# A change to a kernel

A Trainium2 kernel in raw Bass. Each change is traced through the code before it is run; then its result is given, and at the end why.

## The inputs

From the reference program:

~~~python
kernel_name = 'mk_xattn_ffn_d1_seqx_r2_e8ff2b'
~~~

The reference program's inputs, by name, type and shape:

~~~text
x: float32 [2, 2048, 512]
ctx_768: float32 [2, 77, 384]
L0_xattn_Wq: float32 [512, 1024]
L0_xattn_Wk: float32 [384, 1024]
L0_xattn_Wv: float32 [384, 1024]
L0_xattn_Wout: float32 [1024, 512]
L0_xattn_bout: float32 [512]
L0_ffn_W_r: float32 [512, 512]
L0_ffn_W_k: float32 [512, 512]
L0_ffn_W_v: float32 [512, 512]
L0_ffn_mu_r: float32 [512]
L0_ffn_mu_k: float32 [512]
~~~

## The kernel

This version passes the check below. Parts that the changes do not touch are left out, as marked.

~~~python
from contextlib import ExitStack
import concourse.bass as bass
from concourse import mybir
F32 = mybir.dt.float32
F32R = mybir.dt.float32r
ALU = mybir.AluOpType
ACT = mybir.ActivationFunctionType
X = mybir.AxisListType.X
P = 128
Q = 32
HEADS = 8
STRETCH = 1.5
EPS = 1e-5
BANK = 512
def xattn_ffn(nc, x, ctx_768, Wq, Wk, Wv, Wout, bout, W_r, W_k, W_v, mu_r, mu_k, out):
    batches, seq, D = x.shape
    C = ctx_768.shape[2]
    J = ctx_768.shape[0] * ctx_768.shape[1]
    inner = Wq.shape[1]
    DH = inner // HEADS
    assert DH == P and D == 4 * P and C % P == 0 and P < J < 2 * P
    DC = D // P
    CC = C // P
    TILES = batches * seq // P
    GROUP = 4
    GROUPS = TILES // GROUP
    GROUPS_PER_BATCH = seq // P // GROUP
    HPB = BANK // J
    HEAD_BANKS = [(b, min(b + HPB, HEADS)) for b in range(0, HEADS, HPB)]
    assert len(HEAD_BANKS) == 3 and GROUPS_PER_BATCH == 4
    SCALE = float(DH) ** -0.5
    HJ = HEADS * J
    QK = 2 * J
    FULL = QK // Q
    REST = QK - FULL * Q
    BLOCKS = FULL + 2
    WIDE = BLOCKS * Q
# ... lines 38 to 40 left out
    HIGH_ROWS = ONE1 + 1 - (FULL + 1) * Q
    SPLIT = J // Q
    FIRST = J - SPLIT * Q
    assert 0 < FIRST < Q and Q - REST < REST
    P_GROUPS = [(0, 4), (4, 8), (8, BLOCKS)]
    EARLY = HEAD_BANKS[1][1]
# ... lines 47 to 50 left out
    x_dram = nc.dram_tensor("x_rows", (TILES * P, D), F32, kind="Internal").ap()
    p_dram = nc.dram_tensor("prob_rows", (TILES * P, 4 * WIDE), F32, kind="Internal").ap()
    act_dram = nc.dram_tensor("square_rows", (TILES * P, D), F32, kind="Internal").ap()
    x2_dram = nc.dram_tensor("x2_rows", (TILES * P, D), F32, kind="Internal").ap()
    with ExitStack() as stack:
        base = -(-nc.sbuf_base // 64) * 64
        cursor = [base]
        def size_of(shape):
            n = 4
            for s in shape[1:]:
                n *= s
            return -(-n // 32) * 32
        def sb(name, shape, dt=F32, at=None):
            offset = cursor[0] if at is None else at
            if at is None:
                cursor[0] += size_of(shape)
            assert offset + size_of(shape) <= nc.sbuf_top, (name, offset, size_of(shape), nc.sbuf_top)
            return nc.alloc_sbuf_tensor_at(name, shape, dt, offset=offset)
# ... lines 69 to 81 left out
        normed = sb("normed", [P, D])
        normed2 = sb("normed2", [P, D])
        handed = sb("handed", [P, D])
        xT_hi = sb("xT_hi", [P, DC, P], F32R)
        at_xT = cursor[0]
        xT = sb("xT", [P, DC, P])
        xT_lo = sb("xT_lo", [P, DC, P], F32R, at=at_xT)
# ... lines 89 to 100 left out
        mixed, mixed_hi, mixed_lo = {}, {}, {}
# ... lines 102 to 107 left out
        act_handed = sb("act_handed", [P, D])
        at_actT = cursor[0]
        actT = sb("actT", [P, DC, P])
        act_lo = sb("act_lo", [P, DC, P], F32R, at=at_actT)
        act_hi = sb("act_hi", [P, DC, P], F32R)
# ... lines 113 to 116 left out
        xn2T = sb("xn2T", [P, DC, P + 1])
# ... lines 118 to 166 left out
        def bank(name):
            return stack.enter_context(nc.psum_tensor(name, [P, BANK], F32))
        S = [bank(f"scores{i}") for i in range(3)]
        T = [bank(f"ffn{i}") for i in range(3)]
        O = bank("attended")
        XB = bank("spare")
        def sem(name):
            return stack.enter_context(nc.semaphore(name))
# ... lines 175 to 201 left out
        xn_stored, xn_handed = sem("xn_stored"), sem("xn_handed")
        x_turned, xT_hi_ready, xT_ready = sem("x_turned"), sem("xT_hi_ready"), sem("xT_ready")
# ... lines 204 to 213 left out
        xn2_stored, xn2_handed, xn2T_ready = sem("xn2_stored"), sem("xn2_handed"), sem("xn2T_ready")
# ... lines 215 to 220 left out
        act_stored, act_landed, act_turned, act_hi_ready, act_split = (
            sem("act_stored"), sem("act_landed"), sem("act_turned"), sem("act_hi_ready"), sem("act_split"))
# ... lines 223 to 226 left out
        def begun(n):
            return not isinstance(n, int) or n >= 0
        def is_tile(t):
            return not isinstance(t, int) or 0 <= t < TILES
        def turned_by_pe(t):
            return isinstance(t, int) and t < 2
        def is_last(t):
            return isinstance(t, int) and t == TILES - 1
        def place(g, s):
            return 4 * g + s
        def comes_in_steps(t):
            return is_tile(t) and not (isinstance(t, int) and t < 6)
        def turns(eng, step):
            with eng.Fori(1, GROUPS - 1) as g:
                for s in range(GROUP):
                    step(g, s)
            for s in range(GROUP):
                step(GROUPS - 1, s)
            step(GROUPS, 0)
        def x_view(rows):
            return rows[:].rearrange("p (c k) -> p c k", k=P)
        def in_quarters(rows):
            return rows[:].rearrange("p (c q i) -> p c q i", q=4, i=Q)
        def by_quarter(rows):
            return rows[:].rearrange("p (q c i) -> p c q i", q=4, i=Q)
        def head_columns(h):
            return h // 2, slice((h % 2) * J, (h % 2 + 1) * J)
        def score_banks(t):
            return T if isinstance(t, int) and t == 1 else S
        WQ_BANKS = T + [XB]
        A_BANKS = [S, T]
        V_BANKS = [XB, T[0], T[1]]
        B_BANKS = [S[0], S[1], S[2], XB]
        LAST_BANKS = [XB, S[2]]
        block = stack.enter_context(nc.Block())
        @block.sync
        def _(sp):
            wq_rows = Wq.rearrange("(c p) n -> p c n", p=P)
            def load_rows(dst, src, loaded):
                sp.dma_start(dst[:], src.rearrange("(c p) n -> p c n", p=P)).then_inc(loaded, 16)
            def load_x_in(i):
                sp.dma_start(x_in[i][:], xt[i * P:(i + 1) * P, :]).then_inc(x_loaded[i], 16)
# ... lines 269 to 279 left out
            def load_quarters(w, src):
                rows = src.rearrange("(b i) (q k) -> q i b k", i=Q, q=4)
                for q in range(4):
                    sp.dma_start(raw_w[w][q * Q:(q + 1) * Q, :, :], rows[q]).then_inc(ffn_loaded[w], 16)
# ... lines 284 to 288 left out
            def load_bias():
                sp.wait_ge(bias_cleared, 1)
                bias = bout.rearrange("(a d) -> a d", a=1)
                for row in (ONE1 % Q, ONE2 % Q):
                    sp.dma_start(bias_rows[row:row + 1, :], bias).then_inc(bias_loaded, 16)
            def store_x(t):
                sp.wait_ge(xn_ready, t + 1)
                sp.dma_start(x_dram[bass.ds(t * P, P), :], normed[:]).then_inc(xn_stored, 16)
            def hand(dram, t, landed, to=handed):
                rows = dram[bass.ds(t * P, P), :].rearrange("(r i) (q k) -> q i r k", i=Q, q=4)
                for q in range(4):
                    sp.dma_start(to[q * Q:(q + 1) * Q, :].rearrange("i (r k) -> i r k", r=4), rows[q]
                                 ).then_inc(landed, 16)
            def hand_x(t):
                sp.wait_ge(xn_stored, 16 * (t - 1))
                if begun(t - 5):
                    sp.wait_ge(xn2T_ready, 1 if isinstance(t, int) and t == 5 else t - 3)
                elif begun(t - 3):
                    sp.wait_ge(x_turned, t)
                hand(x_dram, t, xn_handed)
            def store_probs(t):
                sp.wait_ge(probs_ready, t + 1)
                sp.dma_start(p_dram[bass.ds(t * P, P), :], probs[:].rearrange("p q k -> p (q k)")
                             ).then_inc(probs_stored, 16)
            def hand_probs(t):
                sp.wait_ge(probs_stored, 16 * (t + 1))
                if begun(t - 1):
                    sp.wait_ge(probs_turned, t)
                rows = p_dram[bass.ds(t * P, P), :].rearrange("(r i) (q k) -> q i r k", i=Q, q=4)
                for q in range(4):
                    sp.dma_start(probs_handed[q * Q:(q + 1) * Q, :, :], rows[q]).then_inc(probs_landed, 16)
            def store_x2(t):
                sp.wait_ge(xn2_ready, t + 1)
                sp.dma_start(x2_dram[bass.ds(t * P, P), :], normed2[:]).then_inc(xn2_stored, 16)
            def hand_x2(t):
                sp.wait_ge(xn2_stored, 16 * (t + 1))
                if not begun(t - 3):
                    sp.wait_ge(x_turned, 5 if t == 0 else 6)
                    if begun(t - 2):
                        sp.wait_ge(xn2T_ready, t)
                elif is_tile(t + 3):
                    sp.wait_ge(x_turned, t + 4)
                else:
                    sp.wait_ge(xn2T_ready, t)
                hand(x2_dram, t, xn2_handed)
            def store_squares(t):
                sp.wait_ge(square_ready, t + 1)
                sp.dma_start(act_dram[bass.ds(t * P, P), :], act[:]).then_inc(act_stored, 16)
            def hand_squares(t):
                sp.wait_ge(act_stored, 16 * (t + 1))
                if begun(t - 1):
                    sp.wait_ge(act_turned, t)
                hand(act_dram, t, act_landed, act_handed)
            def load_x(t, slot):
                sp.wait_ge(x2_ready, t - 3)
                sp.dma_start(x_in[slot][:], xt[bass.ds(t * P, P), :]).then_inc(x_loaded[slot], 16)
            def store(t, slot):
                sp.wait_ge(out_ready, t + 1)
                sp.dma_start(yt[bass.ds(t * P, P), :], x2[slot][:]).then_inc(stored[slot], 16)
            def store_last():
                rows = yt[(TILES - 1) * P:TILES * P, :]
                for i in range(2):
                    cols = slice(i * D // 2, (i + 1) * D // 2)
                    sp.wait_ge(last_ready, i + 1)
                    sp.dma_start(rows[:, cols], x2[3][:, cols]).then_inc(stored[3], 16)
            def step(g, s):
                t = place(g, s)
                if comes_in_steps(t + 3):
                    store_x(t + 3)
                store(t - 3, (s + 1) % 4)
                if comes_in_steps(t + 3):
                    hand_x(t + 3)
                if is_tile(t + 4):
                    load_x(t + 4, s)
                if is_tile(t + 2):
                    store_probs(t + 2)
                if is_tile(t - 1) and not is_last(t - 1):
                    store_squares(t - 1)
                if is_tile(t) and not is_last(t):
                    store_x2(t)
                if is_tile(t - 1) and not is_last(t - 1):
                    hand_squares(t - 1)
                if is_tile(t) and not is_last(t):
                    hand_x2(t)
                if is_tile(t + 2):
                    hand_probs(t + 2)
            load_bias()
            store_x(2)
            hand_x(2)
# ... lines 378 to 396 left out
            hand_x2(0)
            store_x(5)
            load_x(4, 0)
            store_probs(3)
            load_x(5, 1)
            hand_x(5)
            store_x2(1)
            hand_probs(3)
            hand_x2(1)
            load_x(6, 2)
            store_probs(4)
            store_squares(0)
            store_x2(2)
            hand_probs(4)
            hand_squares(0)
            hand_x2(2)
            store_x(6)
            store_squares(1)
            hand_x(6)
            hand_squares(1)
            store_probs(5)
            load_x(7, 3)
            hand_probs(5)
            store_x2(3)
            store(0, 0)
            hand_x2(3)
# ... lines 423 to 430 left out
        def _(te):
            def three_passes(psum, left, right, first, last):
                te.matmul(psum, left[0], right[0], start=first, stop=False)
                te.matmul(psum, left[0], right[1], start=False, stop=False)
                return te.matmul(psum, left[1], right[0], start=False, stop=last)
            def turn_x(t):
                te.wait_ge(xn_ready, t + 1)
                if begun(t - 1):
                    te.wait_ge(xT_ready, t)
                rows = normed2 if t else normed
                for c in range(DC):
                    last = te.transpose(O[:, c * P:(c + 1) * P], rows[:, c * P:(c + 1) * P], identity[:])
                last.then_inc(x_turned, 1)
            def scores(t):
                te.wait_ge(xT_ready, t + 1)
# ... lines 446 to 480 left out
            def ffn_rows(bank, parts, weights, meanwhile=None):
                for c in range(DC):
                    rows = tuple(p[:, c, :] for p in parts)
                    last = three_passes(bank[:], rows, tuple(w[:, c, :] for w in weights), c == 0, c == DC - 1)
                    if c == 0 and meanwhile:
                        meanwhile()
                return last
            def key_rows(t):
                if begun(t - 1):
                    te.wait_ge(relu_ready, t)
                else:
                    te.wait_ge(W_ready, DC)
                te.wait_ge(mixed_split["k"], t + 1)
                ffn_rows(T[1], (mixed_hi["k"], mixed_lo["k"]), WT["k"]).then_inc(k_done, 1)
            def gate_rows(t, meanwhile=None):
                if begun(t - 1):
                    te.wait_ge(gate_ready, t)
                else:
                    te.wait_ge(W_ready, 2 * DC)
                te.wait_ge(mixed_split["r"], t + 1)
                ffn_rows(T[0], (mixed_hi["r"], mixed_lo["r"]), WT["r"], meanwhile).then_inc(r_done, 1)
            def value_rows(t):
                if begun(t - 1):
                    te.wait_ge(gated, t)
                else:
                    te.wait_ge(W_ready, 3 * DC)
                te.wait_ge(act_split, t + 1)
                ffn_rows(T[2], (act_hi, act_lo), WT["v"]).then_inc(kv_done, 1)
            def turn_last_x2():
                te.wait_ge(xn2_ready, TILES)
                te.wait_ge(exp_done, 3 * TILES)
                for c in range(DC):
                    last = te.transpose(S[0][:, c * P:(c + 1) * P], normed2[:, c * P:(c + 1) * P], identity[:])
                last.then_inc(last_turned, 1)
            def turn_last_squares():
                te.wait_ge(square_ready, TILES)
                for c in range(DC):
                    last = te.transpose(S[1][:, c * P:(c + 1) * P], normed[:, c * P:(c + 1) * P], identity[:])
                last.then_inc(act_turned, 1)
            def last_value_rows():
                te.wait_ge(act_split, TILES)
                for i, bank in enumerate(LAST_BANKS):
                    cols = slice(i * D // 2, (i + 1) * D // 2)
                    for c in range(DC):
                        last = three_passes(bank[:, 0:D // 2], (act_hi[:, c, :], act_lo[:, c, :]),
                                            tuple(w[:, c, cols] for w in WT["v"]), c == 0, c == DC - 1)
                    last.then_inc(last_done, 1)
            def step(g, s):
                t = place(g, s)
                if is_tile(t + 2):
                    scores(t + 2)
                if is_tile(t):
                    attend(t)
                if is_last(t):
                    value_rows(t - 3)
                key_rows(t - 1)
                gate_rows(t - 1, turn_last_x2 if is_last(t) else None)
                if is_last(t - 1):
                    turn_last_squares()
                if not is_last(t + 1):
                    value_rows(t - 2)
                if is_last(t - 1):
                    last_value_rows()
# ... lines 544 to 565 left out
            def keep_busy(n):
                for _ in range(n):
                    te.matmul(T[0][:, 0:P], normed[:, 0:P], normed[:, 0:P], start=True, stop=True)
# ... lines 569 to 651 left out
        def _(act_e):
            copy = nc.scalar.copy
            def x_norm(t, slot):
                act_e.wait_ge(shift1_ready, t + 1)
                if begun(t - 3):
                    act_e.wait_ge(xn_stored, 16 * (t - 2))
                elif begun(t - 2):
                    act_e.wait_ge(x_turned, 1)
                to = x_view((normed, normed2)[t]) if turned_by_pe(t) else by_quarter(normed)
                rows = x_in[slot] if slot is not None else x_early[t - 4]
                rows = x_view(rows) if turned_by_pe(t) else in_quarters(rows)
                nc.scalar.activation(to, rows, ACT.Identity, bias=shift1[:], scale=rstd1[:]).then_inc(xn_ready, 1)
            def x2_norm(t, slot):
                act_e.wait_ge(shift2_ready, t + 1)
                if begun(t - 1):
                    act_e.wait_ge(xn2_stored, 16 * t)
                else:
                    act_e.wait_ge(x_turned, 2)
                to = in_quarters(normed2) if is_last(t) else normed2[:]
                rows = by_quarter(x2[slot]) if is_last(t) else x2[slot][:]
                nc.scalar.activation(to, rows, ACT.Identity, bias=shift2[:], scale=rstd2[:]).then_inc(xn2_ready, 1)
            def x_hi(t):
                act_e.wait_ge(x_turned, t + 1)
                if begun(t - 2):
                    act_e.wait_ge(scores_done, 3 * t)
                copy((x1T[0] if isinstance(t, int) and t == 1 else xT_hi)[:], x_view(O) if turned_by_pe(t) else xT[:]).then_inc(xT_hi_ready, 1)
            def exponentials(t, b):
                h0, h1 = HEAD_BANKS[b]
                if b == 0:
                    if begun(t - 1):
                        act_e.wait_ge(probs_stored, 16 * t)
                act_e.wait_ge(max_ready, 3 * t + b + 1)
                for h in range(h0, h1):
                    q, cols = head_columns(h)
                    last = nc.scalar.activation(probs[:, q, cols], score_banks(t)[b][:, (h - h0) * J:(h - h0 + 1) * J],
                                                ACT.Exp, bias=neg_max[:, h:h + 1], accum_out=row_sum[:, h:h + 1])
                last.then_inc(exp_done, 1)
            def normalise_early(t):
                act_e.wait_ge(inv_ready, 2 * t + 1)
                for h in range(EARLY):
                    q, cols = head_columns(h)
                    last = nc.scalar.mul(probs[:, q, cols], probs[:, q, cols], inv_sum[:, h:h + 1])
                last.then_inc(normalised_early, 1)
            def pack_hi(t):
                act_e.wait_ge(normalised_early, t + 1)
                act_e.wait_ge(normalised_late, t + 1)
                rest = probs[:, :, FULL * Q:QK]
                copy(probs_high[:, :, HIGH1:HIGH1 + REST], rest)
                copy(probs_high[:, :, HIGH2:HIGH2 + REST], rest).then_inc(high_ready, 1)
            def probs_hi(t, g):
                c0, c1 = P_GROUPS[g]
                if g == 0:
                    act_e.wait_ge(probs_turned, t + 1)
                    if begun(t - 1):
                        act_e.wait_ge(attended, t)
                copy(pT_hi[:, c0:c1, :], pT[:, c0:c1, :]).then_inc(pT_hi_ready, 1)
            def mixed_high(w, t):
                act_e.wait_ge(mixed_ready[w], t + 1)
                copy(mixed_hi[w][:], mixed[w][:]).then_inc(mixed_hi_ready[w], 1)
            def squares_hi(t):
                act_e.wait_ge(act_turned, t + 1)
                if begun(t - 1):
                    act_e.wait_ge(kv_done, t)
                copy(act_hi[:], x_view(S[1]) if is_last(t) else actT[:]).then_inc(act_hi_ready, 1)
            def squares(t):
                act_e.wait_ge(k_done, t + 1)
                if is_last(t):
                    act_e.wait_ge(xn_stored, 16 * (TILES - 2))
                if begun(t - 1):
                    act_e.wait_ge(act_stored, 16 * t)
                nc.scalar.activation(act[:], T[1][:], ACT.Relu).then_inc(relu_ready, 1)
                act_e.wait_ge(relu_ready, t + 1)
                to, rows = (in_quarters(normed), by_quarter(act)) if is_last(t) else (act[:], act[:])
                nc.scalar.activation(to, rows, ACT.Square).then_inc(square_ready, 1)
            def open_gate(t, half):
                act_e.wait_ge(r_done, t + 1)
                if begun(t - 2):
                    act_e.wait_ge(out_ready, t - 1)
                nc.scalar.activation(gate[half][:], T[0][:], ACT.Tanh, scale=0.5).then_inc(gate_ready, 1)
            def weights_hi(w):
                for c in range(DC):
                    act_e.wait_ge(W_turned, 3 * DC if w == "k" else DC * "krv".index(w) + DC)
                    if w == "v":
                        nc.scalar.mul(WT[w][0][:, c, :], turned_w[w][:, c, :], 0.5).then_inc(W_hi_ready, 1)
                    else:
                        copy(WT[w][0][:, c, :], turned_w[w][:, c, :]).then_inc(W_hi_ready, 1)
            def values_hi(c):
                act_e.wait_ge(B_done, c + 1)
                bank = B_BANKS[c % len(B_BANKS)]
                if c < FULL:
                    copy(B_hi[:, c, :], bank[:]).then_inc(B_hi_ready, 1)
                else:
                    copy(B_packed[:, 0, :], bank[:]).then_inc(packed_ready, 1)
            def packed_values_hi():
                act_e.wait_ge(packed_rows_ready, 1)
                copy(packed_high[:], packed_rows[:]).then_inc(packed_hi_ready, 1)
            def step(g, s):
                t = place(g, s)
                if comes_in_steps(t + 3):
                    x_norm(t + 3, (s + 3) % 4)
                if not is_last(t) and not is_last(t - 1):
                    squares_hi(t - 2)
                if is_tile(t + 2):
                    exponentials(t + 2, 0)
                mixed_high("k", t - 1)
                if is_tile(t + 2):
                    exponentials(t + 2, 1)
                mixed_high("r", t - 1)
                if is_tile(t + 2):
                    exponentials(t + 2, 2)
                    normalise_early(t + 2)
                if is_tile(t + 3):
                    x_hi(t + 3)
                if is_tile(t + 2):
                    pack_hi(t + 2)
                if is_last(t):
                    x2_norm(t, s)
                if is_last(t) or is_last(t - 1):
                    squares_hi(t - 2)
                squares(t - 1)
                if is_tile(t) and not is_last(t):
                    x2_norm(t, s)
                if is_tile(t + 1):
                    for i in range(3):
                        probs_hi(t + 1, i)
                open_gate(t - 1, (s + 1) % 2)
                if is_last(t - 1):
                    squares_hi(t - 1)
            nc.scalar.dma_start(ctx1[:], ctx_rows[P:J, :]).then_inc(ctx_loaded, 16)
            act_e.wait_ge(ctxT_turned, 1)
            copy(ctxT[:], XB[:, 0:CC * J].rearrange("p (c j) -> p c j", j=J)).then_inc(ctxT_ready, 1)
            for b, (h0, h1) in enumerate(HEAD_BANKS):
                act_e.wait_ge(keys_shifted, b + 1)
# ... lines 785 to 788 left out
            for h in range(1, HEADS, 2):
                act_e.wait_ge(wq_turned, h + 1)
                copy(wqT[:, h, :], WQ_BANKS[h % len(WQ_BANKS)][:]).then_inc(wqT_odd_ready, 1)
            for c in range(DC):
                for b, (h0, h1) in enumerate(HEAD_BANKS):
                    act_e.wait_ge(A_done, 3 * c + b + 1)
                    copy(A_hi[:, c, h0 * J:h1 * J], A_BANKS[c % 2][b][:, 0:(h1 - h0) * J]).then_inc(A_hi_ready, 1)
                if c == 0:
                    x_norm(0, 0)
# ... lines 798 to 853 left out
            pack_hi(4)
            squares(0)
            x2_norm(2, 2)
            for i in range(3):
                probs_hi(3, i)
            mixed_high("k", 1)
            open_gate(0, 0)
            mixed_high("r", 1)
            x_norm(6, 2)
            for b in range(2):
                exponentials(5, b)
            squares_hi(0)
            exponentials(5, 2)
            normalise_early(5)
            squares(1)
            x_hi(6)
            pack_hi(5)
            mixed_high("k", 2)
            open_gate(1, 1)
            mixed_high("r", 2)
            squares_hi(1)
# ... lines 875 to 881 left out
        def _(dve):
            v = nc.vector
            def low_part(dst, value, hi):
                return v.tensor_tensor(dst, value, hi.bitcast(F32), ALU.subtract)
            def statistics(rows, raw, stats, raw_ready, stats_ready, t):
                v.bn_stats(raw[:], rows[:]).then_inc(raw_ready, 1)
                dve.wait_ge(raw_ready, t + 1)
                dve.nop(nofuse=True)
                v.bn_aggr(stats[:], raw[:]).then_inc(stats_ready, 1)
            def x_statistics(t, slot, loads):
                if slot is None:
                    dve.wait_ge(early_loaded[t - 4], 16)
                else:
                    dve.wait_ge(x_loaded[slot], 16 * loads)
                if begun(t - 1):
                    dve.wait_ge(shift1_ready, t)
                statistics(x_in[slot] if slot is not None else x_early[t - 4], raw1, stats1, raw1_ready, stats1_ready, t)
            def turn_blocks(dst, src, width):
                blocks = "p (r k i) -> p r k i"
                return v.transpose(dst.rearrange("p k (r i) -> p r k i", i=Q),
                                   src.rearrange(blocks, r=4, k=width, i=Q))
            def x_turn(t):
                dve.wait_ge(xn_handed, 64 * (t - 1))
                dve.wait_ge(scores_done, 3 * t)
                turn_blocks(xT[:], handed[:], DC).then_inc(x_turned, 1)
            def x_lo(t):
                dve.wait_ge(xT_hi_ready, t + 1)
                hi, lo = x1T if isinstance(t, int) and t == 1 else (xT_hi, xT_lo)
                low_part(lo[:], x_view(O) if turned_by_pe(t) else xT[:], hi[:]).then_inc(xT_ready, 1)
            def x2_turn(t):
                if begun(t - 1):
                    dve.wait_ge(halo_kept, t)
                    dve.wait_ge(mixed_ready["r"], t)
                if is_last(t):
                    dve.wait_ge(last_turned, 1)
                    v.tensor_copy(xn2T[:, :, 1:P + 1], x_view(S[0])).then_inc(xn2T_ready, 1)
                    return
                dve.wait_ge(xn2_handed, 64 * (t + 1))
                turn_blocks(xn2T[:, :, 1:P + 1], handed[:], DC).then_inc(xn2T_ready, 1)
            def squares_turn(t):
                dve.wait_ge(act_landed, 64 * (t + 1))
                if begun(t - 1):
                    dve.wait_ge(kv_done, t)
                turn_blocks(actT[:], act_handed[:], DC).then_inc(act_turned, 1)
            def squares_lo(t):
                dve.wait_ge(act_hi_ready, t + 1)
                low_part(act_lo[:], x_view(S[1]) if is_last(t) else actT[:], act_hi[:]).then_inc(act_split, 1)
            def probs_turn(t):
                dve.wait_ge(probs_landed, 64 * (t + 1))
                if begun(t - 1):
                    dve.wait_ge(attended, t)
                else:
                    dve.wait_ge(packed_rows_ready, 1)
                turn_blocks(pT[:], probs_handed[:].rearrange("p r k -> p (r k)"), BLOCKS).then_inc(probs_turned, 1)
            def probs_lo(t, g):
                c0, c1 = P_GROUPS[g]
                c1 = min(c1, FULL)
                dve.wait_ge(pT_hi_ready, 3 * t + g + 1)
                low_part(pT_lo[:, c0:c1, :], pT[:, c0:c1, :], pT_hi[:, c0:c1, :]).then_inc(pT_ready, 1)
            def maxima(t, b):
                h0, h1 = HEAD_BANKS[b]
                dve.wait_ge(scores_done, 3 * t + b + 1)
                v.tensor_reduce(neg_max[:, h0:h1], score_banks(t)[b][:, 0:(h1 - h0) * J].rearrange("p (h j) -> p h j", j=J),
                                X, ALU.max, negate=True).then_inc(max_ready, 1)
            def inverse_early(t):
                dve.wait_ge(exp_done, 3 * t + 2)
                if begun(t - 1):
                    dve.wait_ge(normalised_early, t)
                v.reciprocal(inv_sum[:, 0:EARLY], row_sum[:, 0:EARLY]).then_inc(inv_ready, 1)
            def normalise_late(t):
                dve.wait_ge(exp_done, 3 * t + 3)
                v.reciprocal(inv_sum[:, EARLY:HEADS], row_sum[:, EARLY:HEADS]).then_inc(inv_ready, 1)
                dve.wait_ge(inv_ready, 2 * t + 2)
                heads = probs[:, EARLY // 2, 0:QK].rearrange("p (h j) -> p h j", j=J)
                scale = inv_sum[:, EARLY:HEADS].unsqueeze(2).to_broadcast([P, HEADS - EARLY, J])
                v.tensor_tensor(heads, heads, scale, ALU.mult).then_inc(normalised_late, 1)
            def pack_lo(t):
                dve.wait_ge(high_ready, t + 1)
                rest = probs[:, :, FULL * Q:QK]
                low_part(rest, rest, probs_high[:, :, HIGH1:HIGH1 + REST]).then_inc(probs_ready, 1)
            def add_x(t, g, slot):
                dve.wait_ge(attended, t + 1)
                if begun(t - 4):
                    dve.wait_ge(stored[slot], 16 * g)
                    dve.wait_ge(x_loaded[slot], 16 * g + 16)
                v.tensor_tensor(x2[slot][:], O[:], x_in[slot][:], ALU.add).then_inc(x2_ready, 1)
                dve.wait_ge(x2_ready, t + 1)
                if begun(t - 1):
                    dve.wait_ge(shift2_ready, t)
                statistics(x2[slot], raw2, stats2, raw2_ready, stats2_ready, t)
            def mix_change(t):
                dve.wait_ge(xn2T_ready, t + 1)
                if begun(t - 1):
                    dve.wait_ge(halo_ready, t)
                else:
                    dve.wait_ge(halo_zeroed, 1)
                v.tensor_tensor(delta[:], xn2T[:, :, 1:P + 1], xn2T[:, :, 0:P], ALU.subtract).then_inc(delta_ready, 1)
            def mix(w, t):
                dve.wait_ge(delta_ready, t + 1)
                if begun(t - 1):
                    dve.wait_ge(r_done if w == "r" else k_done, t)
                for c in range(DC):
                    last = v.scalar_tensor_tensor(out=mixed[w][:, c, :], in0=delta[:, c, :], scalar=mu[w][:, c:c + 1],
                                                  in1=xn2T[:, c, 0:P], op0=ALU.mult, op1=ALU.add)
                last.then_inc(mixed_ready[w], 1)
            def mixed_low(w, t):
                dve.wait_ge(mixed_hi_ready[w], t + 1)
                low_part(mixed_lo[w][:], mixed[w][:], mixed_hi[w][:]).then_inc(mixed_split[w], 1)
            def open_values(t, half):
                dve.wait_ge(gate_ready, t + 1)
                dve.wait_ge(kv_done, t + 1)
                v.scalar_tensor_tensor(out=gate[half][:], in0=gate[half][:], scalar=1.0, in1=T[2][:],
                                       op0=ALU.add, op1=ALU.mult).then_inc(gated, 1)
            def last_rows():
                dve.wait_ge(gate_ready, TILES)
                for i, bank in enumerate(LAST_BANKS):
                    cols = slice(i * D // 2, (i + 1) * D // 2)
                    dve.wait_ge(last_done, i + 1)
                    v.scalar_tensor_tensor(out=gate[1][:, cols], in0=gate[1][:, cols], scalar=1.0,
                                           in1=bank[:, 0:D // 2], op0=ALU.add, op1=ALU.mult).then_inc(last_gated, 1)
                    dve.wait_ge(last_gated, i + 1)
                    v.tensor_tensor(x2[3][:, cols], gate[1][:, cols], x2[3][:, cols], ALU.add).then_inc(last_ready, 1)
            def weights_turn(w, blocks):
                dve.wait_ge(ffn_loaded[w], 64)
                if w == "v":
                    dve.wait_ge(W_turned, 2 * DC)
                to = turned_w[w][:].rearrange("p k (b r i) -> p b r k i", r=4, i=Q)
                for b in blocks:
                    rows = raw_w[w][:, 4 * b:4 * b + 4, :].rearrange("p r (k i) -> p r k i", i=Q)
                    v.transpose(to[:, b], rows).then_inc(W_turned, 1)
            def weights_lo(w, chunks=range(DC)):
                for c in chunks:
                    hi, lo = WT[w][0][:, c, :], WT[w][1][:, c, :]
                    dve.wait_ge(W_hi_ready, DC * "krv".index(w) + c + 1)
                    if w == "v":
                        v.scalar_tensor_tensor(out=lo, in0=turned_w[w][:, c, :], scalar=0.5, in1=hi.bitcast(F32),
                                               op0=ALU.mult, op1=ALU.subtract).then_inc(W_ready, 1)
                    else:
                        low_part(lo, turned_w[w][:, c, :], hi).then_inc(W_ready, 1)
            def values_lo(c):
                dve.wait_ge(B_hi_ready, c + 1)
                low_part(B_lo[:, c, :], B_BANKS[c % len(B_BANKS)][:], B_hi[:, c, :]).then_inc(B_ready, 1)
            def pack_values():
                dve.wait_ge(bias_loaded, 32)
                dve.wait_ge(B_done, BLOCKS)
                v.tensor_tensor(packed_rows[:], B_BANKS[(FULL + 1) % len(B_BANKS)][:], bias_rows[:], ALU.add
                                ).then_inc(packed_rows_ready, 1)
            def pack_values_lo():
                dve.wait_ge(packed_hi_ready, 1)
                dve.wait_ge(rows_marked, 1)
                low_part(packed_part[:], packed_rows[:], packed_high[:]).then_inc(packed_lo_ready, 1)
                dve.wait_ge(packed_lo_ready, 1)
                v.tensor_scalar(packed_part[:], packed_part[:], low_rows[:], None, ALU.mult).then_inc(packed_part_ready, 1)
                dve.wait_ge(packed_part_ready, 1)
                v.scalar_tensor_tensor(out=B_packed[:, 1, :], in0=packed_high[:].bitcast(F32), scalar=high_rows[:],
                                       in1=packed_part[:], op0=ALU.mult, op1=ALU.add).then_inc(packed_ready, 1)
            def step(g, s):
                t = place(g, s)
                if comes_in_steps(t + 3):
                    x_statistics(t + 3, (s + 3) % 4, g + (s + 3) // 4 + 1)
                if not is_last(t) and not is_last(t - 1):
                    open_values(t - 3, (s + 1) % 2)
                    squares_turn(t - 2)
                if is_tile(t + 2):
                    maxima(t + 2, 0)
                x2_turn(t - 1)
                mix_change(t - 1)
                mix("k", t - 1)
                if is_last(t) or is_last(t - 1):
                    mixed_low("k", t - 1)
                if is_last(t):
                    add_x(t, g, s)
                if is_tile(t + 2):
                    maxima(t + 2, 1)
                mix("r", t - 1)
                if is_tile(t + 2):
                    maxima(t + 2, 2)
                    inverse_early(t + 2)
                if not is_last(t) and not is_last(t - 1):
                    mixed_low("k", t - 1)
                    squares_lo(t - 2)
                mixed_low("r", t - 1)
                if is_tile(t + 3):
                    x_turn(t + 3)
                if is_tile(t + 2):
                    normalise_late(t + 2)
                if is_tile(t + 3):
                    x_lo(t + 3)
                if is_tile(t + 2):
                    pack_lo(t + 2)
                if is_last(t - 1):
                    open_values(t - 3, (s + 1) % 2)
                if is_last(t) or is_last(t - 1):
                    squares_turn(t - 2)
                    squares_lo(t - 2)
                if is_last(t):
                    open_values(t - 3, (s + 1) % 2)
                elif is_tile(t):
                    add_x(t, g, s)
                if is_tile(t + 1):
                    probs_turn(t + 1)
                    for i in range(3):
                        probs_lo(t + 1, i)
                if is_last(t - 1):
                    squares_lo(t - 1)
                    open_values(t - 2, s % 2)
# ... lines 1088 to 1186 left out
            add_x(2, 0, 2)
            probs_turn(3)
            mix("k", 1)
            for i in range(3):
                probs_lo(3, i)
            mixed_low("k", 1)
            mix("r", 1)
            x_statistics(6, 2, 2)
            mixed_low("r", 1)
            for b in range(2):
                maxima(5, b)
            weights_lo("v", range(0, 2))
            squares_turn(0)
            maxima(5, 2)
            weights_lo("v", range(2, 4))
            inverse_early(5)
            squares_lo(0)
            x2_turn(2)
            normalise_late(5)
            mix_change(2)
            mix("k", 2)
            x_turn(6)
            x_lo(6)
            pack_lo(5)
            mix("r", 2)
            mixed_low("k", 2)
            mixed_low("r", 2)
            squares_turn(1)
            add_x(3, 0, 3)
# ... lines 1216 to 1223 left out
        def _(pool):
# ... lines 1225 to 1236 left out
            def x_root(t):
                inverse_root(stats1, var1, rstd1, shift1, stats1_ready, var1_ready, rstd1_ready, shift1_ready,
                             xn_ready, t)
            def x2_root(t):
                inverse_root(stats2, var2, rstd2, shift2, stats2_ready, var2_ready, rstd2_ready, shift2_ready,
                             xn2_ready, t)
            def keep_halo(t, pick):
                pool.wait_ge(xn2T_ready, t + 1)
                pool.nop(nofuse=True)
                gp.tensor_copy(halo[:, :, 1:4], xn2T[:, :, P:P + 1].to_broadcast([P, DC, 3])).then_inc(halo_kept, 1)
                pool.wait_ge(halo_kept, t + 1)
                pool.wait_ge(mixed_ready["r"], t + 1)
                pool.nop(nofuse=True)
                gp.tensor_copy(xn2T[:, :, 0:1], halo[:, :, bass.ds(pick, 1)]).then_inc(halo_ready, 1)
            def output(t, half, slot):
                pool.wait_ge(gated, t + 1)
                gp.tensor_tensor(x2[slot][:], gate[half][:], x2[slot][:], ALU.add).then_inc(out_ready, 1)
# ... lines 1254 to 1265 left out
            def step(g, s):
                t = place(g, s)
                if comes_in_steps(t + 3):
                    x_root(t + 3)
                if not is_last(t):
                    output(t - 3, (s + 1) % 2, (s + 1) % 4)
                if is_tile(t):
                    keep_halo(t - 1, g & (GROUPS_PER_BATCH - 1) if s == 0 else 1)
                if is_tile(t):
                    x2_root(t)
                if is_last(t):
                    output(t - 3, (s + 1) % 2, (s + 1) % 4)
                if is_last(t - 1):
                    output(t - 2, s % 2, (s + 2) % 4)
# ... lines 1280 to 1316 left out
_INS = ["x", "ctx_768", "L0_xattn_Wq", "L0_xattn_Wk", "L0_xattn_Wv", "L0_xattn_Wout", "L0_xattn_bout",
        "L0_ffn_W_r", "L0_ffn_W_k", "L0_ffn_W_v", "L0_ffn_mu_r", "L0_ffn_mu_k"]
def kernel(**inputs):
# ... lines 1320 to 1325 left out
    for name in _INS:
        a = _np.ascontiguousarray(inputs[name])
        arrays[f"in_{name}"] = a
        args.append(nc.dram_tensor(f"in_{name}", a.shape, _mybir.dt.from_np(a.dtype), kind="ExternalInput").ap())
    shape = inputs["x"].shape
    args.append(nc.dram_tensor("out_0", shape, _mybir.dt.float32, kind="ExternalOutput").ap())
# ... lines 1332 to 1335 left out
~~~

## The check

Each version is built for the chip and then run in the instruction-level simulator with its race detector on. The run must end, and the outputs must be finite and agree with the reference within bounds. A version can fail by a data race, a semaphore race, a deadlock, NaN or inf, wrong values, a read of memory that it has not written, or a refusal by the build. The simulator fills memory that was never written with NaN and refuses most reads of bytes that still belong to an earlier tile.

## Change 1, to the kernel above

~~~diff
--- before.py
+++ after.py
@@ -82,6 +82,7 @@
         normed = sb("normed", [P, D])
         normed2 = sb("normed2", [P, D])
         handed = sb("handed", [P, D])
+        handed2 = sb("handed2", [P, D])
         xT_hi = sb("xT_hi", [P, DC, P], F32R)
         at_xT = cursor[0]
         xT = sb("xT", [P, DC, P])
@@ -294,18 +295,16 @@
             def store_x(t):
                 sp.wait_ge(xn_ready, t + 1)
                 sp.dma_start(x_dram[bass.ds(t * P, P), :], normed[:]).then_inc(xn_stored, 16)
-            def hand(dram, t, landed, to=handed):
+            def hand(to, dram, t, landed):
                 rows = dram[bass.ds(t * P, P), :].rearrange("(r i) (q k) -> q i r k", i=Q, q=4)
                 for q in range(4):
                     sp.dma_start(to[q * Q:(q + 1) * Q, :].rearrange("i (r k) -> i r k", r=4), rows[q]
                                  ).then_inc(landed, 16)
             def hand_x(t):
                 sp.wait_ge(xn_stored, 16 * (t - 1))
-                if begun(t - 5):
-                    sp.wait_ge(xn2T_ready, 1 if isinstance(t, int) and t == 5 else t - 3)
-                elif begun(t - 3):
+                if begun(t - 3):
                     sp.wait_ge(x_turned, t)
-                hand(x_dram, t, xn_handed)
+                hand(handed, x_dram, t, xn_handed)
             def store_probs(t):
                 sp.wait_ge(probs_ready, t + 1)
                 sp.dma_start(p_dram[bass.ds(t * P, P), :], probs[:].rearrange("p q k -> p (q k)")
@@ -322,23 +321,18 @@
                 sp.dma_start(x2_dram[bass.ds(t * P, P), :], normed2[:]).then_inc(xn2_stored, 16)
             def hand_x2(t):
                 sp.wait_ge(xn2_stored, 16 * (t + 1))
-                if not begun(t - 3):
-                    sp.wait_ge(x_turned, 5 if t == 0 else 6)
-                    if begun(t - 2):
-                        sp.wait_ge(xn2T_ready, t)
-                elif is_tile(t + 3):
-                    sp.wait_ge(x_turned, t + 4)
-                else:
+                if begun(t - 1):
                     sp.wait_ge(xn2T_ready, t)
-                hand(x2_dram, t, xn2_handed)
+                hand(handed2, x2_dram, t, xn2_handed)
             def store_squares(t):
                 sp.wait_ge(square_ready, t + 1)
                 sp.dma_start(act_dram[bass.ds(t * P, P), :], act[:]).then_inc(act_stored, 16)
             def hand_squares(t):
                 sp.wait_ge(act_stored, 16 * (t + 1))
+                sp.nop(nofuse=True)
                 if begun(t - 1):
                     sp.wait_ge(act_turned, t)
-                hand(act_dram, t, act_landed, act_handed)
+                hand(act_handed, act_dram, t, act_landed)
             def load_x(t, slot):
                 sp.wait_ge(x2_ready, t - 3)
                 sp.dma_start(x_in[slot][:], xt[bass.ds(t * P, P), :]).then_inc(x_loaded[slot], 16)
@@ -358,20 +352,20 @@
                 store(t - 3, (s + 1) % 4)
                 if comes_in_steps(t + 3):
                     hand_x(t + 3)
+                if is_tile(t + 1):
+                    hand_probs(t + 1)
+                if is_tile(t + 2):
+                    store_probs(t + 2)
                 if is_tile(t + 4):
                     load_x(t + 4, s)
-                if is_tile(t + 2):
-                    store_probs(t + 2)
+                if is_tile(t) and not is_last(t):
+                    store_x2(t)
                 if is_tile(t - 1) and not is_last(t - 1):
                     store_squares(t - 1)
                 if is_tile(t) and not is_last(t):
-                    store_x2(t)
+                    hand_x2(t)
                 if is_tile(t - 1) and not is_last(t - 1):
                     hand_squares(t - 1)
-                if is_tile(t) and not is_last(t):
-                    hand_x2(t)
-                if is_tile(t + 2):
-                    hand_probs(t + 2)
             load_bias()
             store_x(2)
             hand_x(2)
@@ -397,26 +391,25 @@
             hand_x2(0)
             store_x(5)
             load_x(4, 0)
+            hand_x(5)
             store_probs(3)
             load_x(5, 1)
-            hand_x(5)
             store_x2(1)
+            hand_x2(1)
             hand_probs(3)
-            hand_x2(1)
             load_x(6, 2)
-            store_probs(4)
             store_squares(0)
             store_x2(2)
-            hand_probs(4)
             hand_squares(0)
             hand_x2(2)
+            store_probs(4)
             store_x(6)
+            hand_x(6)
+            hand_probs(4)
             store_squares(1)
-            hand_x(6)
             hand_squares(1)
             store_probs(5)
             load_x(7, 3)
-            hand_probs(5)
             store_x2(3)
             store(0, 0)
             hand_x2(3)
@@ -518,11 +511,12 @@
                     last = te.transpose(S[1][:, c * P:(c + 1) * P], normed[:, c * P:(c + 1) * P], identity[:])
                 last.then_inc(act_turned, 1)
             def last_value_rows():
+                last_hi, last_lo = mixed_hi["k"], mixed_lo["k"]
                 te.wait_ge(act_split, TILES)
                 for i, bank in enumerate(LAST_BANKS):
                     cols = slice(i * D // 2, (i + 1) * D // 2)
                     for c in range(DC):
-                        last = three_passes(bank[:, 0:D // 2], (act_hi[:, c, :], act_lo[:, c, :]),
+                        last = three_passes(bank[:, 0:D // 2], (last_hi[:, c, :], last_lo[:, c, :]),
                                             tuple(w[:, c, cols] for w in WT["v"]), c == 0, c == DC - 1)
                     last.then_inc(last_done, 1)
             def step(g, s):
@@ -710,9 +704,12 @@
                 copy(mixed_hi[w][:], mixed[w][:]).then_inc(mixed_hi_ready[w], 1)
             def squares_hi(t):
                 act_e.wait_ge(act_turned, t + 1)
+                if is_last(t):
+                    copy(mixed_hi["k"][:], x_view(S[1])).then_inc(act_hi_ready, 1)
+                    return
                 if begun(t - 1):
                     act_e.wait_ge(kv_done, t)
-                copy(act_hi[:], x_view(S[1]) if is_last(t) else actT[:]).then_inc(act_hi_ready, 1)
+                copy(act_hi[:], actT[:]).then_inc(act_hi_ready, 1)
             def squares(t):
                 act_e.wait_ge(k_done, t + 1)
                 if is_last(t):
@@ -749,28 +746,25 @@
                 t = place(g, s)
                 if comes_in_steps(t + 3):
                     x_norm(t + 3, (s + 3) % 4)
-                if not is_last(t) and not is_last(t - 1):
-                    squares_hi(t - 2)
                 if is_tile(t + 2):
                     exponentials(t + 2, 0)
                 mixed_high("k", t - 1)
                 if is_tile(t + 2):
                     exponentials(t + 2, 1)
+                if not is_last(t) and not is_last(t - 1):
+                    squares_hi(t - 2)
                 mixed_high("r", t - 1)
                 if is_tile(t + 2):
                     exponentials(t + 2, 2)
                     normalise_early(t + 2)
+                    pack_hi(t + 2)
                 if is_tile(t + 3):
                     x_hi(t + 3)
-                if is_tile(t + 2):
-                    pack_hi(t + 2)
-                if is_last(t):
+                if is_tile(t):
                     x2_norm(t, s)
                 if is_last(t) or is_last(t - 1):
                     squares_hi(t - 2)
                 squares(t - 1)
-                if is_tile(t) and not is_last(t):
-                    x2_norm(t, s)
                 if is_tile(t + 1):
                     for i in range(3):
                         probs_hi(t + 1, i)
@@ -854,21 +848,21 @@
             pack_hi(4)
             squares(0)
             x2_norm(2, 2)
+            mixed_high("k", 1)
             for i in range(3):
                 probs_hi(3, i)
-            mixed_high("k", 1)
             open_gate(0, 0)
+            x_norm(6, 2)
             mixed_high("r", 1)
-            x_norm(6, 2)
             for b in range(2):
                 exponentials(5, b)
             squares_hi(0)
             exponentials(5, 2)
             normalise_early(5)
             squares(1)
+            mixed_high("k", 2)
+            pack_hi(5)
             x_hi(6)
-            pack_hi(5)
-            mixed_high("k", 2)
             open_gate(1, 1)
             mixed_high("r", 2)
             squares_hi(1)
@@ -925,7 +919,10 @@
                 turn_blocks(actT[:], act_handed[:], DC).then_inc(act_turned, 1)
             def squares_lo(t):
                 dve.wait_ge(act_hi_ready, t + 1)
-                low_part(act_lo[:], x_view(S[1]) if is_last(t) else actT[:], act_hi[:]).then_inc(act_split, 1)
+                if is_last(t):
+                    low_part(mixed_lo["k"][:], x_view(S[1]), mixed_hi["k"][:]).then_inc(act_split, 1)
+                    return
+                low_part(act_lo[:], actT[:], act_hi[:]).then_inc(act_split, 1)
             def probs_turn(t):
                 dve.wait_ge(probs_landed, 64 * (t + 1))
                 if begun(t - 1):
@@ -1039,47 +1036,49 @@
                 t = place(g, s)
                 if comes_in_steps(t + 3):
                     x_statistics(t + 3, (s + 3) % 4, g + (s + 3) // 4 + 1)
-                if not is_last(t) and not is_last(t - 1):
+                ends = is_last(t) or is_last(t - 1)
+                if not ends:
                     open_values(t - 3, (s + 1) % 2)
-                    squares_turn(t - 2)
                 if is_tile(t + 2):
                     maxima(t + 2, 0)
                 x2_turn(t - 1)
                 mix_change(t - 1)
                 mix("k", t - 1)
-                if is_last(t) or is_last(t - 1):
+                if ends:
                     mixed_low("k", t - 1)
                 if is_last(t):
                     add_x(t, g, s)
                 if is_tile(t + 2):
                     maxima(t + 2, 1)
+                if not ends:
+                    squares_turn(t - 2)
                 mix("r", t - 1)
                 if is_tile(t + 2):
                     maxima(t + 2, 2)
                     inverse_early(t + 2)
-                if not is_last(t) and not is_last(t - 1):
+                if not ends:
                     mixed_low("k", t - 1)
                     squares_lo(t - 2)
                 mixed_low("r", t - 1)
-                if is_tile(t + 3):
-                    x_turn(t + 3)
                 if is_tile(t + 2):
                     normalise_late(t + 2)
-                if is_tile(t + 3):
-                    x_lo(t + 3)
-                if is_tile(t + 2):
                     pack_lo(t + 2)
                 if is_last(t - 1):
                     open_values(t - 3, (s + 1) % 2)
-                if is_last(t) or is_last(t - 1):
+                if ends:
                     squares_turn(t - 2)
                     squares_lo(t - 2)
                 if is_last(t):
                     open_values(t - 3, (s + 1) % 2)
                 elif is_tile(t):
                     add_x(t, g, s)
+                if is_tile(t + 3):
+                    x_turn(t + 3)
                 if is_tile(t + 1):
                     probs_turn(t + 1)
+                if is_tile(t + 3):
+                    x_lo(t + 3)
+                if is_tile(t + 1):
                     for i in range(3):
                         probs_lo(t + 1, i)
                 if is_last(t - 1):
@@ -1187,29 +1186,29 @@
             add_x(2, 0, 2)
             probs_turn(3)
             mix("k", 1)
+            x_statistics(6, 2, 2)
             for i in range(3):
                 probs_lo(3, i)
             mixed_low("k", 1)
             mix("r", 1)
-            x_statistics(6, 2, 2)
+            maxima(5, 0)
             mixed_low("r", 1)
-            for b in range(2):
-                maxima(5, b)
-            weights_lo("v", range(0, 2))
+            maxima(5, 1)
             squares_turn(0)
             maxima(5, 2)
-            weights_lo("v", range(2, 4))
+            weights_lo("v", range(0, 2))
+            x2_turn(2)
             inverse_early(5)
             squares_lo(0)
-            x2_turn(2)
+            weights_lo("v", range(2, 4))
+            mix_change(2)
             normalise_late(5)
-            mix_change(2)
             mix("k", 2)
             x_turn(6)
+            mixed_low("k", 2)
+            pack_lo(5)
             x_lo(6)
-            pack_lo(5)
             mix("r", 2)
-            mixed_low("k", 2)
             mixed_low("r", 2)
             squares_turn(1)
             add_x(3, 0, 3)
@@ -1269,9 +1268,11 @@
                     x_root(t + 3)
                 if not is_last(t):
                     output(t - 3, (s + 1) % 2, (s + 1) % 4)
+                if is_last(t):
+                    x2_root(t)
                 if is_tile(t):
                     keep_halo(t - 1, g & (GROUPS_PER_BATCH - 1) if s == 0 else 1)
-                if is_tile(t):
+                if is_tile(t) and not is_last(t):
                     x2_root(t)
                 if is_last(t):
                     output(t - 3, (s + 1) % 2, (s + 1) % 4)
~~~

### Trace

1. The hunks in order, without judgement.
- SBUF: new `handed2`, [P, D] F32, 2048 bytes per partition.
- SP: `hand` arguments are reordered. `hand_x` drops its `xn2T_ready` wait and keeps `x_turned`. `hand_x2` drops its `x_turned` waits, keeps `xn2T_ready` and targets `handed2`. `hand_squares` gains a nop.
- SP step: `hand_probs(t + 1)` replaces `hand_probs(t + 2)`, and the stores and hands move. The prologue follows suit and loses `hand_probs(5)`.
- PE: `last_value_rows` reads `mixed_hi["k"]` and `mixed_lo["k"]`.
- ACT: the last `squares_hi` writes `mixed_hi["k"]` with no `kv_done` wait; step and prologue are reordered.
- DVE: the last `squares_lo` writes `mixed_lo["k"]`; step and prologue are reordered.
- Pool: `x2_root` precedes `keep_halo` for the last tile.

2. Is `handed2` read by the turn that should read it? The printed DVE code of `x2_turn` is the place to look. The diff's hunks for DVE touch `squares_lo`, the step and the prologue, and no hunk edits this line: `turn_blocks(xn2T[:, :, 1:P + 1], handed[:], DC).then_inc(xn2T_ready, 1)`. After the change, `x2_turn` therefore still reads `handed`, while `hand(handed2, x2_dram, t, xn2_handed)` writes the x2 rows into `handed2`.

3. Could that name still reach the new buffer? `handed = sb("handed", [P, D])` and `handed2 = sb("handed2", [P, D])` both advance the cursor and pass no `at`, so they are distinct. No printed line rebinds either name, and nothing printed reads `handed2`.

4. What does `x2_turn(0)` get? It waits `xn2_handed` 64, which the four DMAs into `handed2` raise. It then reads `handed`, which holds whatever `hand_x` put there last. SP runs `hand_x(2)` before `hand_x2(0)`, so the bytes are written, finite normalised x rows of an early tile, subject to timing.

5. Does anything order that read against `hand_x`? Formerly `hand_x(5)` waited `xn2T_ready` 1. Now it waits `xn_stored` 64 and `x_turned` 5. SP issues `hand_x2(0)`, `store_x(5)`, `load_x(4, 0)`, `hand_x(5)`. `x2_turn(0)` signals `xn2T_ready`, on which `hand_x(5)` no longer waits. In the old order `x2_turn(0)` had to come before `x_turn(5)` on DVE, because `x_turn(5)` waits for `hand_x(5)`, and `hand_x(5)` waited for that turn. `x_turned` 5 is the increment of `x_turn(4)`. The old `hand_x2(0)` waited for `x_turned` 5, so `x2_turn(0)` follows `x_turn(4)` on DVE. Thus `x_turned` 5 does not cover the read in `x2_turn(0)`, and the four DMAs of `hand_x(5)` may write `handed` during it.

6. The steady state at t = 8. DVE runs `x2_turn(7)` early in the step and reads `handed`. SP runs `hand_x(11)` in the same step, which waits `xn_stored` 160 and `x_turned` 11. The increment to 11 is `x_turn(10)`, DVE step 7. Also needed is `x_norm(11)`, through `xn_ready` 12 and the store. That follows `x_statistics(11)`, the first thing DVE does in step 8. `x2_turn(7)` comes afterwards, behind `open_values(5)` and `maxima(10, 0)`. Nothing makes `hand_x(11)` wait for it: `store(5)` waits `out_ready` 6, which stems from `open_values(5)`, still before the turn. So a DMA write and a DVE read of `handed` are unordered in every loop trip.

7. The opposite direction at t = 8: is the earlier content ordered? `hand_x(10)` landed before `x_turn(10)`, by `xn_handed` 576, in DVE step 7. So `x2_turn(7)` reads tile 10's x rows, or a mix with tile 11's. The values are wrong even without overlap, because x2 rows of tile 7 were due.

8. Does the rest deadlock before reaching this? In DVE step t, `x_turn(t + 3)` needs `hand_x(t + 3)`, and SP reaches it after `store_x(t + 3)` and `store(t - 3)`. Those need the first items of ACT, DVE and Pool. `probs_turn(t + 1)` needs `hand_probs(t + 1)`, next in SP, with `probs_stored` from SP step t − 1. `load_x(t + 4)` needs `add_x(t)`, which precedes both turns. `x2_norm(t)` before `squares(t - 1)` needs `attended`, and `attend(t)` precedes `key_rows(t - 1)` on PE. No cycle appears.

9. Prologue: `exponentials(5, 0)` needs `store_probs(4)`. SP arrives there after `store_squares(0)`, `store_x2(2)`, `hand_squares(0)` and `hand_x2(2)`, all fed by ACT items before `exponentials(5, 0)` and by `x2_turn(1)`, which precedes `mix("k", 1)`. `x_norm(6)` needs `x_statistics(6)` and `load_x(6, 2)`, both earlier. These waits close.

10. Last tile: does writing `mixed_hi["k"]` overtake PE? `squares(TILES - 1)` on ACT waits `k_done` TILES before `squares_hi(TILES - 1)`, so `key_rows` has finished. `squares_lo` follows through `act_hi_ready`, and PE waits `act_split`. This closes, as does the Pool move: `x2_root` of the last tile depends on `add_x`, which DVE runs without waiting for `keep_halo(TILES - 2)`.

11. Space grows by 2048 bytes; several allocations are left out, so the total cannot be formed. The nop in `hand_squares` only sits between two waits.

12. Which fault is met first? The stale source gives wrong values at the end of the run. The unordered pair is met during the run, with the detector on: `hand_x(5)` against `x2_turn(0)`, and then `hand_x(t + 3)` against `x2_turn(t - 1)` in each trip. The missing order follows from the waits, not from a particular timing. The Trainium skill's DMA page says that what a kernel author has for ordering is the completion semaphore, and the wait on `xn2_handed` here does not cover the `hand_x` that SP issues after that `hand_x2`. The forecast is a data race on `handed`, with wrong values behind it as the second candidate.

Verdict before the run: it fails with a data race (chance of passing: 2 in 100).

### Result

The version failed with a data race.

~~~text
RaceCondition: Single-core race (core 0)
READ(handed_69) without proper synchronization with prior op WRITE(handed_69) that updates xn_handed to 208, but this READ only waited on xn_handed >= 192. The prior op is SDMA packets on HWDGE queue of SP (qSPDynamicHW) engines 0,1,2,3,4,5,6,7,8,9,10,11,12,13,14,15 (#73 on engine 0).
Prior Instruction I-243 :  SP DMACopy wait:S[x_turned]>=5 out=[dt.float32@handed_69_set:[[512, 32], [128, 4], [1, 128]]] in=[dt.float32@x_rows_set+327680:[[512, 32], [16384, 4], [1, 128]]] queue=qSPDynamicHW mode=Copy oob_is_err=True cce_op=AluOpType.bypass single_packet=False ant_dge_precooked=True  update:S[xn_handed]+=16
Current Instruction I-3650 : DVE StreamTranspose wait:S[xn2_handed]>=64 out=[dt.float32@xn2T_97_set+1:[[516, 128], [32, 4], [129, 4], [1, 32]]] in=[dt.float32@handed_69_set:[[512, 128], [1, 512]]]  update:S[xn2T_ready]++1
~~~

## Trying a fix

Steps 2 and 5 found this. The prior write of `handed`, behind `x_turned` 5, is `hand_x(5)`, raising `xn_handed` to 208. The current transpose, behind `xn2_handed` 64, is `x2_turn(0)`, covered only to 192. Its source must be `handed2`; renewed waits would leave wrong rows.

~~~diff
--- before.py
+++ after.py
@@ -912,5 +912,5 @@
                     return
                 dve.wait_ge(xn2_handed, 64 * (t + 1))
-                turn_blocks(xn2T[:, :, 1:P + 1], handed[:], DC).then_inc(xn2T_ready, 1)
+                turn_blocks(xn2T[:, :, 1:P + 1], handed2[:], DC).then_inc(xn2T_ready, 1)
             def squares_turn(t):
                 dve.wait_ge(act_landed, 64 * (t + 1))
~~~

`xn2_handed` now covers the bytes that `x2_turn` reads, and `hand_x2(t)` waits `xn2T_ready` t before it rewrites `handed2`. `handed` keeps one reader, `x_turn`, which `x_turned` t orders before `hand_x(t)`. No count or space changes. The remaining risk is a second fault in the reordered steps or the last tile, hidden by the early stop; steps 8 to 10 found no cycle there, so passing is likely. Chance of passing: 87 in 100.

The patched version passed the check.

The run confirms that reading `handed2` closes the reported race and that the remaining waits, the reordered steps and the last tile hold in the simulator; the patched version was not run on a chip. The patch cures the fault, adds no wait and gives up nothing of the change. "`handed` keeps one reader" is counted over printed lines, and no other printed line needs the same repair.

## Why change 1 failed

The rule that decides the case is that a compute engine's read of a buffer needs an order against each DMA, issued by another engine, that writes it, either by a wait that covers the DMA's completion before the read or by a wait that covers the read before the DMA is issued: the wait on `xn2_handed` 64 vouches for the four DMAs of `hand_x2(0)`, and says nothing of `hand_x(5)`, which SP issues after them and which no longer waits for `xn2T_ready` 1.

Before the change `handed` held both kinds of rows. `hand_x2(0)` wrote what `x2_turn(0)` read, and `hand_x(5)` waited for `xn2T_ready` 1.

A chip would be harmed. By the code x2 rows never enter `handed`, so `xn2T` gets wrong rows in any timing, for every tile but the last, whose own rows come from `S[0]`.

The trace in hindsight. The forecast was right. Step 2 found the stale source, and step 5 decided the outcome with the pair that the run reported. Step 11 is loose on one point: in `hand_squares(0)` the second wait is skipped, so the nop stands between a wait and the DMAs, which is harmless.

The wrong values in step 7 follow from the code but were not run to the end. The patched version reads `handed2`, so it lacks both faults. Its pass in the simulator also settles the doubts over deadlock, space and the last tile in steps 8 to 11. Step 8 rested on `attend`, whose lines are left out, step 9 touched a prologue that is partly left out, and step 11 could not form the space total.

To carry over. When a shared staging buffer is split in two and its reuse waits are dropped, check that every reader moved with its writer, and that the semaphore each reader waits on covers the buffer it actually reads.
